# A change to a kernel

A Trainium2 kernel in raw Bass. Each change is traced through the code before it is run; then its result is given, and at the end why.

## The inputs

From the reference program:

~~~python
kernel_name = 'mk_recurrent_d4_jaxref_r8_e7e8e3'
~~~

The reference program's inputs, by name, type and shape:

~~~text
L0_attn_x: float32 [1, 2048, 128]
L0_attn_w_q: float32 [128, 1024]
L0_attn_w_kv: float32 [128, 2048]
L0_attn_w_out: float32 [1024, 128]
L0_ffn_w_gate: int32 [384, 128]
L0_ffn_w_up: int32 [384, 128]
L0_ffn_w_down: int32 [128, 384]
L1_attn_Wq: float32 [256, 128]
L1_attn_Wkv_down: float32 [64, 128]
L1_attn_Wk_up: float32 [256, 64]
L1_attn_Wv_up: float32 [256, 64]
L1_attn_Wo: float32 [128, 256]
L1_ffn_wqkv: float32 [2, 128, 1536]
L1_ffn_q_scale: float32 [2, 64]
L1_ffn_k_scale: float32 [2, 64]
L1_ffn_wo: float32 [2, 512, 128]
L1_ffn_ln_g: float32 [2, 128]
L1_ffn_ln_b: float32 [2, 128]
L1_ffn_w1: float32 [2, 128, 682]
L1_ffn_b1: float32 [2, 682]
L1_ffn_w2: float32 [2, 341, 128]
L1_ffn_b2: float32 [2, 128]
L2_attn_rby: float32 [3]
L2_attn_Wq: float32 [128, 128]
L2_attn_bq: float32 [128]
L2_attn_Wk: float32 [128, 128]
L2_attn_bk: float32 [128]
L2_attn_Wv: float32 [128, 128]
L2_attn_bv: float32 [128]
L2_attn_Wo: float32 [128, 128]
L2_attn_bo: float32 [128]
L2_attn_ln_gamma: float32 [128]
L2_attn_ln_beta: float32 [128]
L2_ffn_w1_w: float32 [512, 128]
L2_ffn_w1_s: float32 [512]
L2_ffn_w2_w: float32 [512, 128]
L2_ffn_w2_s: float32 [512]
L2_ffn_h1_w: float32 [512, 512]
L2_ffn_h1_s: float32 [512]
L2_ffn_h2_w: float32 [512, 512]
L2_ffn_h2_s: float32 [512]
L2_ffn_w3_w: float32 [128, 512]
L2_ffn_w3_s: float32 [128]
L3_attn_lnq_s: float32 [128]
L3_attn_lnq_b: float32 [128]
L3_attn_Wq: float32 [128, 1024]
L3_attn_bq: float32 [1024]
L3_attn_lnk_s: float32 [128]
L3_attn_lnk_b: float32 [128]
L3_attn_Wk: float32 [128, 1024]
L3_attn_bk: float32 [1024]
L3_attn_lnv_s: float32 [128]
L3_attn_lnv_b: float32 [128]
L3_attn_Wv: float32 [128, 1024]
L3_attn_bv: float32 [1024]
L3_attn_Wo: float32 [1024, 128]
L3_attn_bo: float32 [128]
L3_attn_lnm_s: float32 [128]
L3_attn_lnm_b: float32 [128]
L3_attn_W1: float32 [128, 256]
L3_attn_b1: float32 [256]
L3_attn_W2: float32 [256, 128]
L3_attn_b2: float32 [128]
L3_ffn_gamma_x: float32 [128]
L3_ffn_gamma_slot: float32 [128]
L3_ffn_slot_embeds: float32 [8, 64, 128]
L3_ffn_w1: float32 [128, 512]
L3_ffn_w2: float32 [512, 128]
~~~

## The kernel

This version passes the check below. Parts that the changes do not touch are left out, as marked.

~~~python
from contextlib import ExitStack
import numpy as np
import concourse.bass as bass
from concourse import mybir
F32 = mybir.dt.float32
F32R = mybir.dt.float32r
BF16 = mybir.dt.bfloat16
I32 = mybir.dt.int32
ACT = mybir.ActivationFunctionType
ALU = mybir.AluOpType
AX = mybir.AxisListType
P = 128
T = 2048
NT = T // P
D = 128
BANK = 512
KC = 512
NEG = -1.0e30
class Queue:
    def __init__(self, nc, engine, name):
        self.e = engine
        self.sem = nc.alloc_semaphore("done_" + name)
        self.count = 0
        self.seen = {}
    def done(self, ins):
        ins.then_inc(self.sem, 1)
        self.count += 1
        return (self.sem, self.count)
    def wait(self, *tickets):
        for t in tickets:
            if t is not None and self.seen.get(t[0].num, 0) < t[1]:
                self.e.wait_ge(t[0], t[1])
                self.seen[t[0].num] = t[1]
class Loads:
    def __init__(self, nc, name):
        self.sem = nc.alloc_semaphore("loaded_" + name)
        self.count = 0
    def add(self, ins):
        ins.then_inc(self.sem, 16)
        self.count += 16
    def all(self):
        return (self.sem, self.count)
class Core:
    def __init__(self, nc, ctx):
# ... lines 45 to 49 left out
        self.pool = Queue(nc, nc.gpsimd, "pool")
        self.sp = Queue(nc, nc.sync, "sp")
        self.loads = Loads(nc, "all")
        self.stores = Loads(nc, "out")
        self.queues = [self.pe, self.act, self.dve, self.pool, self.sp]
        self.sides = [Loads(nc, f"side{d}") for d in range(2)]
        self.transfers = [self.loads, self.stores] + self.sides
        self.counts = [q.sem for q in self.queues + self.transfers]
    def barrier(self):
        for l in self.transfers:
            if l.count:
                self.sp.wait(l.all())
        nums = [s.num for s in self.counts]
        assert nums == list(range(nums[0], nums[0] + len(nums)))
        self.nc.all_engine_barrier(sems_to_clear=range(nums[0], nums[0] + len(nums)))
        for q in self.queues:
            q.count = 0
            q.seen = {}
        for l in self.transfers:
            l.count = 0
    def load(self, out, in_, queue=None):
        q = queue or self.sp
        self.loads.add(q.e.dma_start(out, in_))
def free(ap):
    return ap.bitcast(F32)
class Attention:
    def __init__(self, core, psum, name, heads, hd, causal=False, last_key_mask=False, scale=1.0):
# ... lines 77 to 89 left out
        self.row = 64 if self.wide else 96
        self.rows = P if self.wide else 96
        self.psum = psum
        self.vbias = [None, None]
        ctx, nc = core.ctx, core.nc
        sb = lambda n, s, d=F32: ctx.enter_context(nc.sbuf_tensor(name + "_" + n, s, d))
        G = self.G
        self.Ka = [[sb(f"Ka{d}{h}", [P, T], F32R) for h in range(G)] for d in range(2)]
        self.Kb = [[sb(f"Kb{d}{h}", [P, T], F32R) for h in range(G)] for d in range(2)] if self.wide else self.Ka
        self.Qa = [sb(f"Qa{h}", [P, 2 * BANK], F32R) for h in range(G)]
        self.Qb = [sb(f"Qb{h}", [P, 2 * BANK], F32R) for h in range(G)] if self.wide else self.Qa
        self.V = [sb(f"V{d}", [P, NT, G, self.M]) for d in range(2)]
        self.W = [sb(f"weights{i}", [P, 1024]) for i in range(4)]
        self.wsum = [sb(f"wsum{i}", [P, 1024]) for i in range(2)] if self.wide else None
        self.Wo = [sb(f"Wo{d}", [P, G // 2, 258]) for d in range(2)]
        self.OT = [sb(f"OT{i}", [P, self.QC]) for i in range(2)]
        self.stage = [sb(f"stage{i}", [P, BANK]) for i in range(2)]
        self.part = [sb(f"part{i}", [P, G, self.qt, T // KC]) for i in range(2)]
        self.negmax = [sb(f"negmax{i}", [P, G, self.qt]) for i in range(2)]
        self.rden = [sb(f"rden{i}", [P, 2]) for i in range(2)]
        self.arrived = core.sides
        self.scaled = None if self.wide else [sb(f"scaled{i}", [P, 2, D]) for i in range(2)]
    def once(self):
        c = self.c
        dve, pool = c.dve, c.pool
        zero, one = self.stage
        z = dve.done(dve.e.memset(zero[:, :], 0.0))
        z1 = dve.done(dve.e.memset(one[:, :], 1.0))
        dve.wait(z, z1)
        lo = self.row
        for t in [k for side in self.Kb for k in side] + self.Qb:
            for b in range(t.shape[1] // BANK):
                f = dve.done(dve.e.tensor_copy(t[lo:P, b * BANK:(b + 1) * BANK], zero[lo:P, :]))
        dve.wait(f)
        for t in [k for side in self.Kb for k in side]:
            for b in range(T // BANK):
                dve.done(dve.e.tensor_copy(t[lo:lo + 1, b * BANK:(b + 1) * BANK], one[lo:lo + 1, :]))
        for d in range(2):
            v = pool.done(pool.e.memset(self.V[d][:, :, :, :], 0.0))
            w = pool.done(pool.e.memset(self.Wo[d][:, :, :], 0.0))
            if not self.wide:
                pool.wait(v)
                pool.done(pool.e.memset(self.V[d][:, :, :, self.hd:self.hd + 1], 1.0))
                dve.wait(w)
                for h in range(self.G):
                    r = h * self.M + self.hd
                    dve.done(dve.e.tensor_copy(self.Wo[d][:, h // 2, 129 * (h % 2) + 128:129 * (h % 2) + 129], c.ident[:, r:r + 1]))
        c.barrier()
    def begin(self, banks):
        self.banks = banks
        self.bankread = [()] * len(banks)
        self.bank = -1
        self.staged = [(), ()]
        self.k = 0
        self.mxread = [None, None]
        self.mxn = 0
        self.qfree = {}
        self.kmade = {}
        self.qmade = {}
        self.vmade = {}
        self.s = 0
        self.chunks = 0
        self.exped, self.used, self.summed = {}, {}, {}
        self.otcopied, self.otread = {}, {}
        self.accw = {}
        self.turned_read = None
        self.un = 0
        self.rread = [None, None]
        self.units = []
        self.kused = None
        self.vread = {}
    def take(self):
        self.bank = (self.bank + 1) % len(self.banks)
        self.Y = self.banks[self.bank]
        self.c.pe.wait(*self.bankread[self.bank])
    def release(self, *readers):
        self.bankread[self.bank] = readers
    def fetch(self, side, g):
        c = self.c
        c.sp.wait((c.pe.sem, c.pe.count), (c.dve.sem, c.dve.count), (c.act.sem, c.act.count))
        self.load(side, g)
    def fetched(self, side):
        self.c.pe.wait(self.arrived[side].all())
        self.prepare(side)
    def prepare(self, side):
        pass
    def split(self, side, h, which, b, staged, i):
# ... lines 177 to 179 left out
        R = self.rows
        dve.wait(staged)
        high = None
        if which == 0:
            s = slice(b * BANK, (b + 1) * BANK)
            Xa = self.Ka[side][h]
            before = self.kfree
        else:
            s = slice(b % 2 * BANK, b % 2 * BANK + BANK)
            Xa = self.Qa[h]
            before = self.qfree.get(b % 2)
        dve.wait(before)
        hi = dve.done(dve.e.tensor_copy(Xa[0:R, s], st[0:R, :]))
        dve.wait(hi)
        if self.wide and which == 0:
            act.wait(staged, before)
            high = act.done(act.e.activation(self.Kb[side][h][0:64, s], st[0:64, :], ACT.Copy))
            last = dve.done(dve.e.tensor_tensor(Xa[64:P, s], st[64:P, :], free(Xa[64:P, s]), ALU.subtract))
        elif self.wide:
            last = dve.done(dve.e.tensor_tensor(self.Qb[h][0:64, s], st[0:64, :], free(Xa[0:64, s]), ALU.subtract))
        else:
            q = slice(32, 64) if which == 0 else slice(64, 96)
            c.pool.wait(hi, staged, (c.pool.sem, c.pool.count))
            last = c.pool.done(c.pool.e.tensor_tensor(Xa[q, s], st[q, :], free(Xa[q, s]), ALU.subtract))
        self.staged[i] = (last, high)
        if which == 0:
# ... lines 206 to 208 left out
    def product(self, side, h, which, b, part):
        c = self.c
        w, src, K = self.proj(side, h, which)[part]
        self.take()
        s = slice(b * BANK, (b + 1) * BANK)
        return c.pe.done(c.pe.e.matmul(self.Y[0:self.rows, :], w[0:K, 0:self.rows], src[0:K, s], start=True, stop=True))
    def project(self, side, h, which, b):
        c = self.c
        def plain():
            made = self.product(side, h, which, b, 0)
            scale, bias = self.affine(side, h, which)
            i = self.k % 2
            self.k += 1
            st = self.stage[i]
            c.act.wait(made, *self.staged[i])
            got = c.act.done(c.act.e.activation(st[0:self.rows, :], self.Y[0:self.rows, :], ACT.Identity, scale=scale, bias=bias))
            self.release(got)
            self.split(side, h, which, b, got, i)
        return [plain]
    def vunit(self, side, b):
        c = self.c
        pe, act = c.pe, c.act
        hd, G = self.hd, self.G
        src, K = self.vsrc()
        self.take()
        for j in range(4):
            kt = 4 * b + j
            o = self.Y[:, j * P:j * P + G * hd]
            mm = pe.e.matmul(o, src[0:K, kt * P:(kt + 1) * P], self.Wv[side][0:K, 0:G * hd], start=True, stop=self.vbias[side] is None)
            if self.vbias[side] is not None:
                mm = pe.e.matmul(o, c.onerow[:, 0:P], self.vbias[side][:, 0:G * hd], start=False, stop=True)
        made = pe.done(mm)
        act.wait(made, self.vread.get(side))
        view = self.Y.rearrange("p (t x) -> p t x", t=4)[:, :, 0:G * hd].rearrange("p t (h d) -> p t h d", h=G)
        t = act.done(act.e.activation(self.V[side][:, 4 * b:4 * b + 4, :, 0:hd], view, ACT.Copy))
        self.release(t)
        self.vmade[side] = t
    def pieces(self, ch):
        out = []
        for h in range(self.G):
            for j in range(self.qt):
                n = (ch * self.qt + j) // 4 + 1 if self.causal else T // KC
                out += [(h, j, p, n) for p in range(n)]
        return out
    def columns(self, ch, j=0):
        return ch * self.QC % (2 * BANK) + j * P
    def piece(self, side, ch, slot, h, j, p, n):
# ... lines 256 to 259 left out
        ps = self.psum.MX[:, i * BANK:(i + 1) * BANK]
# ... lines 261 to 267 left out
        K = self.rows
# ... lines 269 to 271 left out
        made = c.pe.done(mm)
        c.dve.wait(made)
        self.mxread[i] = c.dve.done(c.dve.e.tensor_reduce(self.part[slot][:, h, j, p:p + 1], ps, AX.X, ALU.max))
    def maxima(self, ch, slot):
        n = (ch * self.qt) // 4 + 1 if self.causal else T // KC
        dve = self.c.dve
        dve.wait(*self.mxread)
        self.maxed = dve.done(dve.e.tensor_reduce(self.negmax[slot][:, :, :], self.part[slot][:, :, :, 0:n], AX.X, ALU.max, negate=True))
# ... lines 280 to 287 left out
        made = c.pe.done(mm)
# ... lines 289 to 299 left out
        self.shifted = (first, second)
    def scores(self, side, ch, kt, s, between=()):
        c = self.c
        G, QC = self.G, self.QC
        buf = self.psum.S[:, (s % 2) * 1024:(s % 2) * 1024 + 1024]
        between = list(between)
        c.pe.wait(self.exped.get(s - 2), *(self.shifted if kt == 0 else ()), *self.kmade.get((side, kt // 4), ()))
        kk = slice(kt * P, (kt + 1) * P)
        a = self.columns(ch)
# ... lines 309 to 329 left out
        c.act.wait(made, *self.used.get(s - 4, ()))
        self.exped[s] = c.act.done(c.act.e.activation(self.W[s % 4][:, :], buf, ACT.Exp, scale=self.scale))
    def sums(self, s, kt, n):
        pool = self.c.pool
        if not self.wide or kt == 0:
            return ()
        acc = self.wsum[n % 2]
        a = self.W[(s - 1) % 4] if kt == 1 else acc
        pool.wait(self.exped[s], self.summed.get(s - 1), self.otread.get(n - 2))
        self.summed[s] = pool.done(pool.e.tensor_tensor(acc[:, :], a[:, :], self.W[s % 4][:, :], ALU.add))
        if kt == 1:
            self.used[s - 1] += (self.summed[s],)
        return (self.summed[s],)
    def values(self, side, kt, nk, s, n, between=()):
        c = self.c
        G, QC, M = self.G, self.QC, self.M
        O = self.psum.O
# ... lines 347 to 357 left out
        if kt == nk - 1:
            c.act.wait(t, self.otread.get(n - 2))
            self.otcopied[n] = c.act.done(c.act.e.activation(self.OT[n % 2][:, :], O[:, 0:QC], ACT.Copy))
    def unit(self, side, ch, n, s, j, half):
        c = self.c
        dve, acc = c.dve, c.SACC
        self.take()
        Y = self.Y
        tile = ch * self.qt + j
        c.pe.wait(self.otcopied[n], self.summed.get(s))
        mm = c.pe.e.matmul(Y[:, 0:258], self.OT[n % 2][:, j * P:(j + 1) * P], self.Wo[side][:, half, :], start=True, stop=True)
        if self.wide:
            for i in range(2):
                mm = c.pe.e.matmul(Y[:, 258 + i:259 + i], self.wsum[n % 2][:, i * self.QC + j * P:i * self.QC + (j + 1) * P], c.ones[:, 0:1], start=True, stop=True)
        made = self.otread[n] = c.pe.done(mm)
# ... lines 373 to 380 left out
        else:
            two = self.scaled[self.un % 2]
            c.act.wait(t, self.rread[self.un % 2])
            for x in range(2):
                read = c.act.done(c.act.e.activation(two[:, x, :], Y[:, 129 * x:129 * x + 128], ACT.Copy, scale=r[:, x:x + 1]))
            c.pool.wait(read, self.accw.get(tile))
            for x in range(2):
# ... lines 388 to 392 left out
    def qblock(self, side, b):
        return [u for h in range(self.G) for u in self.project(side, h, 1, b)]
    def keys(self, side):
        return [u for b in range(T // BANK) for h in range(self.G) for u in self.project(side, h, 0, b)]
    def preparation(self, side, ch, slot):
        per = BANK // self.QC
        pieces = [[lambda a=a: self.piece(side, ch, slot, *a) for a in self.pieces(ch) if a[0] == h] for h in range(self.G)]
        out = []
        if ch % per == 0:
            queries = [self.project(side, h, 1, ch // per) for h in range(self.G)]
            out += queries.pop(0)
        else:
            queries = []
        for h in range(self.G):
            if queries:
                out += queries.pop(0)
            out += pieces[h]
        return out + [lambda: self.maxima(ch, slot)]
    def first(self):
        self.begin([self.psum.Y] + [self.psum.bank(i) for i in range(4)])
        self.kfree = None
        self.fetch(0, 0)
        self.fetched(0)
        for f in self.keys(0) + self.qblock(0, 0) + [lambda b=b: self.vunit(0, b) for b in range(4)]:
            f()
        for a in self.pieces(0):
            self.piece(0, 0, 0, *a)
        self.maxima(0, 0)
        self.shift(0, 0)
        self.c.barrier()
    def stretch(self, plan):
        self.begin([self.psum.Y])
        self.shifted = ()
        G, per = self.G, BANK // self.QC
        for at, (side, nxt) in enumerate(plan):
            other = 1 - side
            steps = []
            for ch in range(self.nchunk):
                nk = (ch + 1) * self.qt if self.causal else NT
                steps += [(ch, kt, nk) for kt in range(nk)]
            self.kfree = self.kused
            ahead = []
            if nxt is not None:
                ahead = [lambda: self.fetched(other)] + self.keys(other) + [lambda b=b: self.vunit(other, b) for b in range(4)]
            last = len(steps) if self.causal else sum(1 for ch, kt, nk in steps if ch < self.nchunk - per)
# ... lines 438 to 440 left out
            for i, (ch, kt, nk) in enumerate(steps):
# ... lines 442 to 444 left out
                nside = side if ch + 1 < self.nchunk else other
                more = ch + 1 < self.nchunk or nxt is not None
                if kt == 0:
                    todo = self.preparation(nside, nch, (n + 1) % 2) if more else []
                    total, due, turn = len(todo), max(2, nk - 2), None
                between = []
                while todo and (len(todo) > total - total * (kt + 1) // due or kt + 1 >= due):
                    between.append(todo.pop(0))
                    if not todo:
                        turn = kt + 1
                for f in between[:1]:
                    f()
                keep = 2 if len(between) > 3 or self.wide and len(between) == 2 else 1
                late = between[1 + keep:]
                between = between[1:1 + keep]
                if i + 1 < len(steps):
                    self.scores(side, steps[i + 1][0], steps[i + 1][1], s + 1, between)
                elif nxt is not None and at + 1 < len(plan):
                    self.scores(other, 0, 0, s + 1, between)
                else:
                    for f in between:
                        f()
                if begun is None and not self.units and nxt is not None:
                    begun = i + 5
                    self.fetch(other, nxt)
                if begun is not None and i >= begun:
                    want = min(len(ahead) + done, -(-(i - begun + 1) * (len(ahead) + done) // (last - begun - 1)))
                    while done < want and ahead:
                        ahead.pop(0)()
                        done += 1
                if kt == turn:
                    self.shift(nch, (n + 1) % 2)
                self.values(side, kt, nk, s, n, late)
                if self.units and (nk <= 8 or kt % 2):
                    self.unit(*self.units.pop(0))
                if kt == nk - 1:
# ... lines 481 to 488 left out
    def run(self):
        self.first()
        if self.groups > 2:
            with self.c.nc.Fori(0, self.groups // 2 - 1) as i:
                self.stretch([(0, i * 2 + 1), (1, i * 2 + 2)])
        self.stretch([(0, self.groups - 1), (1, None)])
class RotaryAttention(Attention):
    def __init__(self, core, psum, io):
# ... lines 497 to 499 left out
        sb = lambda n, s, d=F32: ctx.enter_context(nc.sbuf_tensor("L0_" + n, s, d))
# ... lines 501 to 527 left out
    def proj(self, side, h, which):
        return [(self.w[side][h][which], self.c.XNT, P), (self.wturned[side][h][which], self.c.XNT, P)]
# ... lines 530 to 532 left out
        def straight():
            made = self.product(side, h, which, b, 0)
            c.dve.wait(made, *self.staged[which])
            t = c.dve.done(c.dve.e.tensor_tensor(self.stage[which][:, :], self.Y, self.cosT[:, s], ALU.mult))
            self.release(t)
        def turned():
            made = self.product(side, h, which, b, 1)
            c.dve.wait(made, self.turned_read)
            t = c.dve.done(c.dve.e.tensor_tensor(self.turned[:, :], self.Y, self.sinT[:, s], ALU.mult))
            self.release(t)
            c.dve.wait(t)
            st = self.stage[which]
            c.dve.wait(t)
            got = self.turned_read = c.dve.done(c.dve.e.tensor_tensor(st[:, :], st[:, :], self.turned[:, :], ALU.add))
            self.split(side, h, which, b, got, which)
        return [straight, turned]
    def vsrc(self):
        return self.c.XNT, P
class LatentAttention(Attention):
    def __init__(self, core, psum, io):
# ... lines 553 to 555 left out
        sb = lambda n, s, d=F32: ctx.enter_context(nc.sbuf_tensor("L1_" + n, s, d))
# ... lines 557 to 569 left out
    def load(self, side, g):
        io = self.io
        load = lambda o, i: self.arrived[side].add(self.c.nc.sync.dma_start(o, i))
        for h in range(2):
            for third in range(3):
                s = slice(32 * third, 32 * third + 32)
                load(self.w[side][h][0][0:64, s], io["L1_attn_Wk_up"][:, bass.ds(g * 64 + h * 32, 32)])
                load(self.w[side][h][1][:, s], io["L1_attn_Wq"][:, bass.ds(g * 64 + h * 32, 32)])
            load(self.Wo[side][h * 64:h * 64 + 32, 0, 129 * h:129 * h + 128], io["L1_attn_Wo"][bass.ds(g * 64 + h * 32, 32), :])
        load(self.Wv[side][:, :], io["L1_attn_Wv_up"][:, bass.ds(g * 64, 64)])
    def proj(self, side, h, which):
        return [(self.w[side][h][which], (self.latent, self.c.XNT)[which], (64, P)[which])]
    def affine(self, side, h, which):
        return 1.0, 0.0
    def vsrc(self):
        return self.latent, 64
class NarrowAttention(Attention):
    def __init__(self, core, psum, io, factor, xp):
# ... lines 588 to 590 left out
        sb = lambda n, s, d=F32: ctx.enter_context(nc.sbuf_tensor("L2_" + n, s, d))
# ... lines 592 to 600 left out
    def load(self, side, g):
        io = self.io
        load = lambda o, i: self.arrived[side].add(self.c.nc.sync.dma_start(o, i))
        for x, n in enumerate("kq"):
            W = io["L2_attn_W" + n][:, bass.ds(g * 32, 32)].rearrange("p (h d) -> p h d", h=4)
# ... lines 606 to 615 left out
    def prepare(self, side):
        c = self.c
        c.dve.wait(self.arrived[side].all())
        t = c.dve.done(c.dve.e.tensor_scalar(self.qbias[side][:, :], self.bias[side][:, 1, :], self.factor[0:96, :], None, ALU.mult))
        c.act.wait(t)
    def proj(self, side, h, which):
        return [(self.w[side][:, which, h, :], self.xp, P)]
    def affine(self, side, h, which):
        if which:
            return self.factor[0:96, :], self.qbias[side][:, h:h + 1]
        return 1.0, self.bias[side][:, 0, h:h + 1]
    def vsrc(self):
        return self.xp, P
class NormedAttention(Attention):
    def __init__(self, core, psum, io, srcs):
        super().__init__(core, psum, "L3", 16, 64, last_key_mask=True)
        c, nc, ctx = core, core.nc, core.ctx
        self.io, self.srcs = io, srcs
        sb = lambda n, s, d=F32: ctx.enter_context(nc.sbuf_tensor("L3_" + n, s, d))
        self.w = [[[sb(f"w{d}{h}{x}", [P, P]) for x in "kq"] for h in range(2)] for d in range(2)]
        self.Wv = [sb(f"Wv{d}", [P, P]) for d in range(2)]
        self.bias = [sb(f"bias{d}", [P, 2, 2]) for d in range(2)]
        self.qbias = [sb(f"qbias{d}", [P, 2]) for d in range(2)]
        self.vbias = [sb(f"bv{d}", [1, P]) for d in range(2)]
        self.smax = 1.0 / float(D) ** 0.5
        self.once()
# ... lines 642 to 655 left out
    def prepare(self, side):
        c = self.c
        c.dve.wait(self.arrived[side].all())
        t = c.dve.done(c.dve.e.tensor_scalar(self.qbias[side][:, :], self.bias[side][:, 1, :], self.smax, None, ALU.mult))
        c.act.wait(t)
    def proj(self, side, h, which):
        return [(self.w[side][h][which], self.srcs[which], P)]
    def affine(self, side, h, which):
        if which:
            return self.smax, self.qbias[side][:, h:h + 1]
        return 1.0, self.bias[side][:, 0, h:h + 1]
    def vsrc(self):
        return self.srcs[2], P
class Psum:
    def __init__(self, nc, ctx):
        self.all = ctx.enter_context(nc.psum_tensor("banks", [P, 8 * BANK], F32))
        self.S = self.all[:, 0:4 * BANK]
        self.MX = self.all[:, 4 * BANK:6 * BANK]
        self.O = self.all[:, 6 * BANK:7 * BANK]
        self.Y = self.all[:, 7 * BANK:8 * BANK]
    def bank(self, i):
        return self.all[:, i * BANK:(i + 1) * BANK]
# ... lines 678 to 693 left out
class Norm:
    def __init__(self, core, name, n=NT):
        nc, ctx = core.nc, core.ctx
        self.c = core
        self.n = n
        sb = lambda x, s: ctx.enter_context(nc.sbuf_tensor(name + "_" + x, s, F32))
        self.stats = sb("stats", [P, n, 6])
        self.mv = sb("mv", [P, n, 2])
        self.a = sb("a", [P, n])
        self.b = sb("b", [P, n])
        self.rstd = sb("rstd", [P, n])
    def run(self, src, dst, eps=1e-5, ready=(), readers=()):
        dve = self.c.dve
        dve.wait(*ready)
# ... lines 708 to 718 left out
        return out
def to_features(core, psum, src, dst, made, scale=1.0, bias=0.0):
    pe, act = core.pe, core.act
    read = [None] * 2
    for b in range(4):
        ps = psum.bank(b % 2)
        pe.wait(read[b % 2], made[4 * b + 3])
        for j in range(4):
            m = pe.e.transpose(ps[:, j * P:(j + 1) * P], src[:, 4 * b + j, :], core.ident[:, :])
        m = pe.done(m)
        act.wait(m)
        read[b % 2] = act.done(act.e.activation(dst[:, b * BANK:(b + 1) * BANK], ps, ACT.Identity, scale=scale, bias=bias))
    return read[1]
def quantized_ffn(core, psum, io):
    nc = core.nc
    pe, act, dve = core.pe, core.act, core.dve
    with ExitStack() as ctx:
        sb = lambda n, s, d=F32: ctx.enter_context(nc.sbuf_tensor("F0_" + n, s, d))
        H = 384
# ... lines 738 to 748 left out
        read = [None] * 8
# ... lines 750 to 773 left out
def transformer_gate(core, psum, io):
    nc = core.nc
    pe, act, dve, pool = core.pe, core.act, core.dve, core.pool
    HEADS, HID = 8, 341
    HT = [(0, 128), (128, 128), (256, 85)]
    with ExitStack() as ctx:
        sb = lambda n, s, d=F32: ctx.enter_context(nc.sbuf_tensor("F1_" + n, s, d))
# ... lines 781 to 799 left out
        V = sb("V", [P, 5, BANK])
# ... lines 801 to 819 left out
        pool.done(pool.e.memset(kT[:, :, :, :], 0.0))
        core.sp.wait(core.loads.all())
        core.barrier()
        for l in range(2):
# ... lines 824 to 836 left out
            t = [pool.done(pool.e.memset(x, 0.0)) for x in (kT[:, :, :, 0:P], V[:, 0, :], xs[:, 0, :], carry[:, :])]
            core.sp.wait(core.loads.all())
            core.barrier()
            with nc.Fori(0, 4) as c:
# ... lines 841 to 880 left out
                A, B, C = (ssq[:, i, :, :, :] for i in range(3))
# ... lines 882 to 884 left out
                def chain(ins):
                    t = dve.done(ins)
                    dve.wait(t)
                    return t
# ... lines 889 to 897 left out
                def rotate(i, x):
                    v = qn[x][i]
                    over = lambda y, w=64: y.to_broadcast([P, HEADS, w])
                    chain(dve.e.tensor_tensor(v[:, :, :], v[:, :, :], ssq[:, 0, i, x, :].rearrange("p (h a) -> p h a", a=1).to_broadcast([P, HEADS, 64]), ALU.mult))
                    r = rot[x]
                    dve.wait(rread[x])
                    dve.done(dve.e.tensor_tensor(r[:, :, 0:32], v[:, :, 32:64], over(tab[:, i, 2 * x + 1:2 * x + 2, 0:32], 32), ALU.mult))
                    m = dve.done(dve.e.tensor_tensor(r[:, :, 32:64], v[:, :, 0:32], over(tab[:, i, 2 * x + 1:2 * x + 2, 32:64], 32), ALU.mult))
                    dve.wait(m)
                    m = dve.done(dve.e.tensor_tensor(v[:, :, :], v[:, :, :], over(tab[:, i, 2 * x:2 * x + 1, :]), ALU.mult))
                    pool.wait(m)
                    rread[x] = turned[x, i] = pool.done(pool.e.tensor_tensor(v[:, :, :], v[:, :, :], r[:, :, :], ALU.add))
# ... lines 910 to 915 left out
                def keys(i):
                    ps = psum.bank(4)
                    pe.wait(free4[0], turned[1, i])
                    for j in range(4):
                        m = pe.e.transpose(ps[:, j * P:(j + 1) * P], qn[1][i][:, 2 * j:2 * j + 2, :].rearrange("p h d -> p (h d)"), core.ident[:, :])
                    m = pe.done(m)
                    act.wait(m)
                    ps = ps.rearrange("p (j t) -> p j t", j=4)
                    s = slice((1 + i) * P, (2 + i) * P)
                    act.done(act.e.activation(kT[0:64, :, 0, s], ps[0:64, :, :], ACT.Copy))
                    kmade[i] = free4[0] = act.done(act.e.activation(kT[64:P, :, 1, s], ps[64:P, :, :], ACT.Copy))
                def queries(i):
                    ps = psum.bank(4)
                    pe.wait(free4[0], turned[0, i])
                    for j in range(4):
                        m = pe.e.transpose(ps[:, j * P:(j + 1) * P], qn[0][i][:, 2 * j:2 * j + 2, :].rearrange("p h d -> p (h d)"), core.ident[:, :])
                    m = pe.done(m)
                    act.wait(m, qused[i % 2])
                    qmade[i] = free4[0] = act.done(act.e.activation(qT[i % 2][:, :, :], ps.rearrange("p (j t) -> p j t", j=4), ACT.Copy))
                def softmax(v):
                    i, hs = v // 2, slice(4 * (v % 2), 4 * (v % 2) + 4)
                    S = S4[:, (v % 2) * 1024:(v % 2) * 1024 + 1024]
# ... lines 938 to 953 left out
                def turn(v):
                    S = S4[:, (v % 2) * 1024:(v % 2) * 1024 + 1024]
                    pe.wait(expd[v])
                    for x in range(8):
                        m = pe.e.transpose(S[:, x * P:(x + 1) * P], wts[v % 2][:, x // 2, x % 2 * P:(x % 2 + 1) * P], core.ident[:, :])
                    m = wread[v] = pe.done(m)
                    dve.wait(m, pvread[v - 2] if v > 1 else None)
                    copied[v] = dve.done(dve.e.tensor_copy(wT[v % 2][:, :, :].rearrange("p a b -> p (a b)"), S))
                    bufread[v % 2] = (copied[v],)
# ... lines 963 to 979 left out
                def turn_heads(i):
                    ps = psum.bank(6)
                    pe.wait(free4[1], free4[2])
                    for j in range(4):
                        m = pe.e.transpose(ps[:, j * P:(j + 1) * P], o[i % 2][:, j * P:(j + 1) * P], core.ident[:, :])
                    m = oused[i % 2] = pe.done(m)
                    act.wait(m, oTused[i % 2])
                    oTmade[i] = free4[2] = act.done(act.e.activation(oT[i % 2][:, :], ps, ACT.Copy))
                def join_heads(i):
                    ps = psum.bank(7)
                    pe.wait(oTmade[i], free4[3])
                    for j in range(4):
                        m = pe.e.matmul(ps[:, 0:P], oT[i % 2][:, j * P:(j + 1) * P], wo[:, j, :], start=j == 0, stop=j == 3)
                    m = oTused[i % 2] = pe.done(m)
                    dve.wait(m)
                    xnew[i] = free4[3] = dve.done(dve.e.tensor_tensor(xs[:, 1 + i, :], xs[:, 1 + i, :], ps[:, 0:P], ALU.add))
# ... lines 996 to 1078 left out
def ternary_ffn(core, psum, io):
    nc = core.nc
    pe, act, dve = core.pe, core.act, core.dve
    with ExitStack() as ctx:
        sb = lambda n, s, d=F32: ctx.enter_context(nc.sbuf_tensor("F2_" + n, s, d))
        H = 512
# ... lines 1085 to 1104 left out
        read = [None] * 8
# ... lines 1106 to 1145 left out
def attention2(core, psum, io):
    nc, ctx = core.nc, core.ctx
    pe, act, dve, pool = core.pe, core.act, core.dve, core.pool
    sb = lambda n, s, d=F32: ctx.enter_context(nc.sbuf_tensor("A2_" + n, s, d))
# ... lines 1150 to 1157 left out
    def chain(ins):
        t = dve.done(ins)
        dve.wait(t)
        return t
# ... lines 1162 to 1174 left out
    with ExitStack() as tmp:
        st = lambda n, s, d=F32: tmp.enter_context(nc.sbuf_tensor("A2p_" + n, s, d))
# ... lines 1177 to 1201 left out
        read = [None] * 2
# ... lines 1203 to 1212 left out
        core.ctx = own
        NarrowAttention(core, psum, io, factor, xp).run()
        core.ctx = ctx
    with ExitStack() as own:
        core.ctx = own
        rows = own.enter_context(nc.sbuf_tensor("A2_rows", [P, 3, D], F32))
# ... lines 1219 to 1222 left out
        A = core.SACC
# ... lines 1224 to 1227 left out
        made = n.run(lambda i: xpt[:, i, :], lambda i: A[:, i, :], eps=f[:, 3:4])
# ... lines 1229 to 1231 left out
        core.ctx = ctx
def attention3(core, psum, io):
    nc, ctx = core.nc, core.ctx
    pe, act, dve, pool = core.pe, core.act, core.dve, core.pool
    sb = lambda n, s, d=F32: ctx.enter_context(nc.sbuf_tensor("A3_" + n, s, d))
# ... lines 1237 to 1240 left out
    core.lastq = ctx.enter_context(nc.sbuf_tensor("lastq", [P, 2, P], BF16))
    core.lastk = ctx.enter_context(nc.sbuf_tensor("lastk", [P, 2, P], BF16))
    core.load(core.lastq[:, :, :], io["last_q"].bitcast(BF16))
    core.load(core.lastk[:, :, :], io["last_k"].bitcast(BF16))
    with ExitStack() as own:
        core.ctx = own
        srcs = [core.XNT] + [own.enter_context(nc.sbuf_tensor(f"A3_src{i}", [P, T], F32)) for i in range(2)]
        with ExitStack() as inner:
            core.ctx = inner
            z = inner.enter_context(nc.sbuf_tensor("A3_z", [P, NT, D], F32))
# ... lines 1251 to 1258 left out
        core.ctx = own
        NormedAttention(core, psum, io, srcs).run()
        core.ctx = ctx
    with ExitStack() as own:
        core.ctx = own
        st = lambda n, s, d=F32: own.enter_context(nc.sbuf_tensor("A3m_" + n, s, d))
        rows = st("rows", [P, 2, D])
        core.load(rows[:, 0, :], io["L3_attn_bo"].partition_broadcast(P))
        core.load(rows[:, 1, :], io["L3_attn_b2"].partition_broadcast(P))
        W1, W2, b1 = st("W1", [P, 256]), st("W2", [P, 2, P]), st("b1", [P, 2])
        core.load(W1[:, :], io["L3_attn_W1"])
        core.load(W2[:, :, :], io["L3_attn_W2"].rearrange("(j p) d -> p j d", p=P))
        with nc.allow_non_contiguous_dma("256 biases"):
            core.load(b1[:, :], io["L3_attn_b1"].rearrange("(j p) -> p j", p=P))
        z, yT, u = st("z", [P, NT, D]), st("yT", [P, T]), st("u", [P, 2, 2, BANK])
        H = core.SACC
        over = lambda i, n=NT: rows[:, i:i + 1, :].to_broadcast([P, n, D])
        dve.wait(core.loads.all())
        t = dve.done(dve.e.tensor_tensor(H[:, :, :], H[:, :, :], core.XN[:, :, :], ALU.add))
# ... lines 1278 to 1280 left out
        made = n.run(lambda i: H[:, i, :], lambda i: z[:, i, :], ready=(t,))
        to_features(core, psum, z, yT, made, scale=gains[:, 6:7], bias=gains[:, 7:8])
# ... lines 1283 to 1287 left out
        read = [None] * 8
        uread = [None] * 2
        for c in range(4):
            s = slice(c * BANK, (c + 1) * BANK)
            for j in range(2):
                b0 = 2 + (2 * c + j) % 4
# ... lines 1294 to 1307 left out
        core.ctx = ctx
def rms_rows(core, src, dst, sq, ss, gain, n, ready=()):
    act, dve = core.act, core.dve
    dve.wait(*ready)
    t = dve.done(dve.e.tensor_tensor(sq[:, 0:n, :], src, src, ALU.mult))
    dve.wait(t)
    t = dve.done(dve.e.tensor_reduce(ss[:, 0, 0:n], sq[:, 0:n, :], AX.X, ALU.add))
# ... lines 1315 to 1331 left out
    for i in range(n):
        t = dve.done(dve.e.scalar_tensor_tensor(dst[:, i, :], src[:, i, :], ss[:, 0, i:i + 1], gain, ALU.mult, ALU.mult))
    return t
def soft_moe(core, psum, io):
    nc = core.nc
    pe, act, dve, pool = core.pe, core.act, core.dve, core.pool
    NS = 4
    with ExitStack() as ctx:
        sb = lambda n, s, d=F32: ctx.enter_context(nc.sbuf_tensor("F3_" + n, s, d))
        xr = sb("xr", [P, NT, 129])
        xrT = sb("xrT", [P, T])
        se = sb("se", [P, NS, D])
        seT = sb("seT", [P, BANK])
        gain = sb("gain", [P, 2, D])
        sq = sb("sq", [P, NT, D])
        ss = sb("ss", [P, 3, NT])
        w1, w2 = sb("w1", [P, BANK]), sb("w2", [P, NS, D])
        tokmax = sb("tokmax", [P, NT])
        slotpart = sb("slotpart", [P, NS, 4])
        slotmax = sb("slotmax", [P, NS])
        rows = sb("rows", [1, T + BANK])
        E = [sb(f"E{i}", [P, BANK]) for i in range(2)]
        rden = sb("rden", [P, NT])
        slots = sb("slots", [P, NS, D])
        slotsT = sb("slotsT", [P, BANK])
        hid = sb("hid", [P, NS, BANK])
        proc = sb("proc", [P, NS, 129])
        Ct = [sb(f"C{i}", [P, NS, BANK]) for i in range(2)]
        core.load(se[:, :, :], io["L3_ffn_slot_embeds"].rearrange("(a e) t d -> (e t) a d", a=NS))
        core.load(gain[:, 0, :], io["L3_ffn_gamma_x"].partition_broadcast(P))
        core.load(gain[:, 1, :], io["L3_ffn_gamma_slot"].partition_broadcast(P))
        core.load(w1[:, :], io["L3_ffn_w1"])
        core.load(w2[:, :, :], io["L3_ffn_w2"].rearrange("(j p) d -> p j d", p=P))
        pool.done(pool.e.memset(xr[:, :, 128:129], 1.0))
        pool.done(pool.e.memset(proc[:, :, 128:129], 1.0))
        a = rms_rows(core, core.XN[:, :, :], xr[:, :, 0:128], sq, ss, gain[:, 0, :], NT, ready=(core.loads.all(),))
        dve.wait(a)
        b = rms_rows(core, se[:, :, :], se, sq, ss, gain[:, 1, :], NS)
        core.barrier()
        for i in range(5):
            src = (lambda j: xr[:, 4 * i + j, 0:128]) if i < 4 else (lambda j: se[:, j, :])
            for j in range(4):
                m = pe.e.transpose(psum.bank(i)[:, j * P:(j + 1) * P], src(j), core.ident[:, :])
            m = pe.done(m)
            act.wait(m)
            act.done(act.e.activation(xrT[:, i * BANK:(i + 1) * BANK] if i < 4 else seT[:, :], psum.bank(i), ACT.Copy))
        core.barrier()
        read = [None] * 8
        for i in range(NT):
            b0 = i % 4
            pe.wait(read[b0])
            m = pe.done(pe.e.matmul(psum.bank(b0), xrT[:, i * P:(i + 1) * P], seT[:, :], start=True, stop=True))
            dve.wait(m)
            t = read[b0] = dve.done(dve.e.tensor_reduce(tokmax[:, i:i + 1], psum.bank(b0), AX.X, ALU.max, negate=True))
        for i in range(NS):
            for j in range(4):
                b0 = (4 * i + j) % 4
                pe.wait(read[b0])
                m = pe.done(pe.e.matmul(psum.bank(b0), seT[:, i * P:(i + 1) * P], xrT[:, j * BANK:(j + 1) * BANK], start=True, stop=True))
                dve.wait(m)
                t = read[b0] = dve.done(dve.e.tensor_reduce(slotpart[:, i, j:j + 1], psum.bank(b0), AX.X, ALU.max))
        dve.wait(t)
        t = dve.done(dve.e.tensor_reduce(slotmax[:, :], slotpart[:, :, :], AX.X, ALU.max, negate=True))
        pe.wait(t)
        for i in range(NT + NS):
            src = tokmax[:, i:i + 1] if i < NT else slotmax[:, i - NT:i - NT + 1]
            m = pe.e.matmul(psum.all[0:1, i * P:(i + 1) * P], src, core.ident[:, :], start=True, stop=True)
        m = pe.done(m)
        act.wait(m)
        act.done(act.e.activation(rows[:, :], psum.all[0:1, 0:T + BANK], ACT.Copy))
        core.barrier()
        read = [None] * 8
        eread = [None] * 2
        for i in range(NT):
            b0 = 4 + i % 2
            pe.wait(read[b0])
            pe.e.matmul(psum.bank(b0), xrT[:, i * P:(i + 1) * P], seT[:, :], start=True, stop=False)
            m = pe.done(pe.e.matmul(psum.bank(b0), core.onerow[:, 0:P], rows[:, T:T + BANK], start=False, stop=True))
            act.wait(m, eread[i % 2])
            t = read[b0] = act.done(act.e.activation(E[i % 2][:, :], psum.bank(b0), ACT.Exp))
            pe.wait(t)
            for j in range(NS):
                m = pe.e.matmul(psum.bank(j)[:, 0:129], E[i % 2][:, j * P:(j + 1) * P], xr[:, i, :], start=i == 0, stop=i == NT - 1)
            eread[i % 2] = pe.done(m)
        dve.wait(eread[1])
        for j in range(NS):
            t = dve.done(dve.e.reciprocal(rden[:, j:j + 1], psum.bank(j)[:, 128:129]))
            dve.wait(t)
            t = dve.done(dve.e.tensor_scalar(slots[:, j, :], psum.bank(j)[:, 0:128], rden[:, j:j + 1], None, ALU.mult))
        pe.wait(t)
        for j in range(NS):
            m = pe.e.transpose(psum.bank(0)[:, j * P:(j + 1) * P], slots[:, j, :], core.ident[:, :])
        m = pe.done(m)
        act.wait(m)
        t = act.done(act.e.activation(slotsT[:, :], psum.bank(0), ACT.Copy))
        pe.wait(t)
        for j in range(NS):
            m = pe.done(pe.e.matmul(psum.bank(1 + j), w1[:, j * P:(j + 1) * P], slotsT[:, :], start=True, stop=True))
            act.wait(m)
            t = act.done(act.e.activation(hid[:, j, :], psum.bank(1 + j), ACT.Gelu))
        pe.wait(t)
        for q in range(NS):
            for j in range(NS):
                m = pe.e.matmul(psum.bank(5)[:, q * P:(q + 1) * P], hid[:, j, q * P:(q + 1) * P], w2[:, j, :], start=j == 0, stop=j == NS - 1)
        m = pe.done(m)
        act.wait(m)
        act.done(act.e.activation(proc[:, :, 0:128], psum.bank(5).rearrange("p (q d) -> p q d", q=NS), ACT.Copy))
        core.barrier()
        read = [None] * 8
        cread = [None] * 2
        n = 0
        for c in range(4):
            s = slice(c * BANK, (c + 1) * BANK)
            for j in range(NS):
                b0 = n % 4
                n += 1
                pe.wait(read[b0])
                pe.e.matmul(psum.bank(b0), seT[:, j * P:(j + 1) * P], xrT[:, s], start=True, stop=False)
                m = pe.done(pe.e.matmul(psum.bank(b0), core.onerow[:, 0:P], rows[:, s], start=False, stop=True))
                act.wait(m, cread[c % 2])
                t = read[b0] = act.done(act.e.activation(Ct[c % 2][:, j, :], psum.bank(b0), ACT.Exp))
            pe.wait(t)
            for q in range(4):
                b0 = 4 + q
                y = psum.bank(b0)
                pe.wait(read[b0])
                for j in range(NS):
                    m = pe.e.matmul(y[:, 0:129], Ct[c % 2][:, j, q * P:(q + 1) * P], proc[:, j, :], start=j == 0, stop=j == NS - 1)
                cread[c % 2] = m = pe.done(m)
                i = 4 * c + q
                dve.wait(m)
                r = dve.done(dve.e.reciprocal(rden[:, i:i + 1], y[:, 128:129]))
                dve.wait(r)
                read[b0] = dve.done(dve.e.tensor_scalar(core.GATE[:, i, :], y[:, 0:128], rden[:, i:i + 1], None, ALU.mult))
        act.wait(read[7])
        act.done(act.e.activation(core.GATE[:, :, :], core.GATE[:, :, :], ACT.Silu))
        core.barrier()
def residual(core, ready=()):
    dve, pool = core.dve, core.pool
    dve.wait(*ready)
    for i in range(4):
        s = slice(4 * i, 4 * i + 4)
        m = dve.done(dve.e.tensor_tensor(core.GATE[:, s, :], core.GATE[:, s, :], core.SACC[:, s, :], ALU.mult))
        dve.wait(m)
        t = dve.done(dve.e.tensor_tensor(core.X[:, s, :], core.X[:, s, :], core.GATE[:, s, :], ALU.add))
    return t
def norm_layer(core, psum):
    with ExitStack() as ctx:
        core.ctx, keep = ctx, core.ctx
        n = Norm(core, f"N{core.layer}")
        core.ctx = keep
        made = n.run(lambda i: core.X[:, i, :], lambda i: core.XN[:, i, :])
        to_features(core, psum, core.XN, core.XNT, made)
        core.pool.done(core.pool.e.memset(core.SACC[:, :, :], 0.0))
        core.barrier()
START = 0
def program(nc, io, out, stop=99):
    with ExitStack() as ctx:
        core = Core(nc, ctx)
        psum = Psum(nc, ctx)
        sb = lambda n, s, d=F32: ctx.enter_context(nc.sbuf_tensor(n, s, d))
        core.X = sb("X", [P, NT, D])
        core.XN = sb("XN", [P, NT, D])
        core.XNT = sb("XNT", [P, T])
        core.SACC = sb("SACC", [P, NT, D])
        core.GATE = sb("GATE", [P, NT, D])
        core.ident = sb("ident", [P, P])
        core.identb = sb("identb", [P, P], BF16)
        core.ones = sb("ones", [P, 1])
        core.onerow = sb("onerow", [1, P])
        core.load(core.X[:, :, :], io["L0_attn_x"].rearrange("a (t p) d -> p (a t) d", p=P))
        core.load(core.ident[:, :], io["identity"])
        core.dve.wait(core.loads.all())
        core.dve.done(core.dve.e.tensor_copy(core.identb[:, :], core.ident[:, :]))
        core.dve.done(core.dve.e.memset(core.ones[:, :], 1.0))
        core.dve.done(core.dve.e.memset(core.onerow[:, :], 1.0))
        core.barrier()
        def layer(n, gate, attention):
            core.layer = n
            norm_layer(core, psum)
            gate()
            with ExitStack() as own:
                core.ctx = own
                attention()
                residual(core)
                core.barrier()
            core.ctx = ctx
        def attention0():
            core.maskq = core.ctx.enter_context(nc.sbuf_tensor("maskq", [P, 4, BANK], BF16))
            core.maskk = core.ctx.enter_context(nc.sbuf_tensor("maskk", [P, 4, BANK], BF16))
            core.load(core.maskq[:, :, :], io["mask_q"].bitcast(BF16))
            core.load(core.maskk[:, :, :], io["mask_k"].bitcast(BF16))
            RotaryAttention(core, psum, io).run()
        def attention1():
            LatentAttention(core, psum, io).run()
        if START < 1:
            layer(0, lambda: quantized_ffn(core, psum, io), attention0)
        if stop > 1 and START < 2:
            layer(1, lambda: transformer_gate(core, psum, io), attention1)
        if stop > 2 and START < 3:
            layer(2, lambda: ternary_ffn(core, psum, io), lambda: attention2(core, psum, io))
        if stop > 3:
            layer(3, lambda: soft_moe(core, psum, io), lambda: attention3(core, psum, io))
        core.stores.add(nc.sync.dma_start(out.rearrange("a (t p) d -> p (a t) d", p=P), core.X[:, :, :]))
        core.sp.wait(core.stores.all())
def bf16_bits(a):
    return np.ascontiguousarray((a.astype(np.float32).view(np.uint32) >> 16).astype(np.uint16))
# ... lines 1539 to 1578 left out
TURN = ["L0_ffn_w_gate", "L0_ffn_w_up", "L0_ffn_w_down", "L1_attn_Wq", "L1_attn_Wkv_down", "L1_attn_Wk_up",
        "L1_attn_Wv_up", "L1_attn_Wo", "L2_attn_Wq", "L2_attn_Wk", "L2_attn_Wv", "L2_attn_Wo",
        "L2_ffn_w1_w", "L2_ffn_w2_w", "L2_ffn_h1_w", "L2_ffn_h2_w", "L2_ffn_w3_w"]
def kernel(**inputs):
# ... lines 1583 to 1590 left out
    io = {n: nc.dram_tensor(n, a.shape, mybir.dt.from_np(a.dtype), kind="ExternalInput").ap() for n, a in arrays.items()}
    out = nc.dram_tensor("out", (1, T, D), F32, kind="ExternalOutput").ap()
# ... lines 1593 to 1596 left out
~~~

## The check

Each version is built for the chip and then run in the instruction-level simulator with its race detector on. The run must end, and the outputs must be finite and agree with the reference within bounds. A version can fail by a data race, a semaphore race, a deadlock, NaN or inf, wrong values, a read of memory that it has not written, or a refusal by the build. The simulator fills memory that was never written with NaN and refuses most reads of bytes that still belong to an earlier tile.

## Change 1, to the kernel above

~~~diff
--- before.py
+++ after.py
@@ -112,18 +112,24 @@
     def once(self):
         c = self.c
         dve, pool = c.dve, c.pool
+        self.fetch(0, 0)
         zero, one = self.stage
         z = dve.done(dve.e.memset(zero[:, :], 0.0))
         z1 = dve.done(dve.e.memset(one[:, :], 1.0))
-        dve.wait(z, z1)
         lo = self.row
-        for t in [k for side in self.Kb for k in side] + self.Qb:
-            for b in range(t.shape[1] // BANK):
-                f = dve.done(dve.e.tensor_copy(t[lo:P, b * BANK:(b + 1) * BANK], zero[lo:P, :]))
-        dve.wait(f)
-        for t in [k for side in self.Kb for k in side]:
-            for b in range(T // BANK):
-                dve.done(dve.e.tensor_copy(t[lo:lo + 1, b * BANK:(b + 1) * BANK], one[lo:lo + 1, :]))
+        for q, tensors in ((dve, self.Kb[0]), (c.act, self.Kb[1] + self.Qb)):
+            q.wait(z, z1)
+            for rows, src in ((slice(lo, P), zero), (slice(lo, lo + 1), one)):
+                for t in tensors:
+                    if t in self.Qb and src is one:
+                        continue
+                    for b in range(t.shape[1] // BANK):
+                        new, old = t[rows, b * BANK:(b + 1) * BANK], src[rows, :]
+                        if q is dve:
+                            f = dve.done(dve.e.tensor_copy(new, old))
+                        else:
+                            f = c.act.done(c.act.e.activation(new, old, ACT.Copy))
+                q.wait(f)
         for d in range(2):
             v = pool.done(pool.e.memset(self.V[d][:, :, :, :], 0.0))
             w = pool.done(pool.e.memset(self.Wo[d][:, :, :], 0.0))
@@ -411,7 +417,6 @@
     def first(self):
         self.begin([self.psum.Y] + [self.psum.bank(i) for i in range(4)])
         self.kfree = None
-        self.fetch(0, 0)
         self.fetched(0)
         for f in self.keys(0) + self.qblock(0, 0) + [lambda b=b: self.vunit(0, b) for b in range(4)]:
             f()
@@ -1350,6 +1355,8 @@
         slotpart = sb("slotpart", [P, NS, 4])
         slotmax = sb("slotmax", [P, NS])
         rows = sb("rows", [1, T + BANK])
+        halves = [sb(f"rows{i}", [1, T + BANK], F32R) for i in range(2)]
+        one = sb("one", [1, P], F32R)
         E = [sb(f"E{i}", [P, BANK]) for i in range(2)]
         rden = sb("rden", [P, NT])
         slots = sb("slots", [P, NS, D])
@@ -1398,18 +1405,31 @@
             m = pe.e.matmul(psum.all[0:1, i * P:(i + 1) * P], src, core.ident[:, :], start=True, stop=True)
         m = pe.done(m)
         act.wait(m)
-        act.done(act.e.activation(rows[:, :], psum.all[0:1, 0:T + BANK], ACT.Copy))
+        t = act.done(act.e.activation(rows[:, :], psum.all[0:1, 0:T + BANK], ACT.Copy))
+        act.done(act.e.activation(one[:, :], core.onerow[:, :], ACT.Copy))
+        dve.wait(t)
+        t = dve.done(dve.e.tensor_copy(halves[0][:, :], rows[:, :]))
+        dve.wait(t)
+        dve.done(dve.e.tensor_tensor(halves[1][:, :], rows[:, :], free(halves[0][:, :]), ALU.subtract))
         core.barrier()
+        def shifted(ps, by, what, s):
+            pe.e.matmul(ps, by, what, start=True, stop=False)
+            pe.e.matmul(ps, one[:, :], halves[0][:, s], start=False, stop=False)
+            return pe.done(pe.e.matmul(ps, one[:, :], halves[1][:, s], start=False, stop=True))
         read = [None] * 8
         eread = [None] * 2
-        for i in range(NT):
+        def weights(i):
             b0 = 4 + i % 2
             pe.wait(read[b0])
-            pe.e.matmul(psum.bank(b0), xrT[:, i * P:(i + 1) * P], seT[:, :], start=True, stop=False)
-            m = pe.done(pe.e.matmul(psum.bank(b0), core.onerow[:, 0:P], rows[:, T:T + BANK], start=False, stop=True))
+            m = shifted(psum.bank(b0), xrT[:, i * P:(i + 1) * P], seT[:, :], slice(T, T + BANK))
             act.wait(m, eread[i % 2])
-            t = read[b0] = act.done(act.e.activation(E[i % 2][:, :], psum.bank(b0), ACT.Exp))
-            pe.wait(t)
+            read[b0] = act.done(act.e.activation(E[i % 2][:, :], psum.bank(b0), ACT.Exp))
+        weights(0)
+        for i in range(NT):
+            made = read[4 + i % 2]
+            if i + 1 < NT:
+                weights(i + 1)
+            pe.wait(made)
             for j in range(NS):
                 m = pe.e.matmul(psum.bank(j)[:, 0:129], E[i % 2][:, j * P:(j + 1) * P], xr[:, i, :], start=i == 0, stop=i == NT - 1)
             eread[i % 2] = pe.done(m)
@@ -1439,18 +1459,18 @@
         core.barrier()
         read = [None] * 8
         cread = [None] * 2
-        n = 0
+        def combine(c):
+            for j in range(NS):
+                pe.wait(read[j])
+                m = shifted(psum.bank(j), seT[:, j * P:(j + 1) * P], xrT[:, c * BANK:(c + 1) * BANK], slice(c * BANK, (c + 1) * BANK))
+                act.wait(m, cread[c % 2])
+                read[j] = act.done(act.e.activation(Ct[c % 2][:, j, :], psum.bank(j), ACT.Exp))
+        combine(0)
         for c in range(4):
-            s = slice(c * BANK, (c + 1) * BANK)
-            for j in range(NS):
-                b0 = n % 4
-                n += 1
-                pe.wait(read[b0])
-                pe.e.matmul(psum.bank(b0), seT[:, j * P:(j + 1) * P], xrT[:, s], start=True, stop=False)
-                m = pe.done(pe.e.matmul(psum.bank(b0), core.onerow[:, 0:P], rows[:, s], start=False, stop=True))
-                act.wait(m, cread[c % 2])
-                t = read[b0] = act.done(act.e.activation(Ct[c % 2][:, j, :], psum.bank(b0), ACT.Exp))
-            pe.wait(t)
+            made = read[NS - 1]
+            if c < 3:
+                combine(c + 1)
+            pe.wait(made)
             for q in range(4):
                 b0 = 4 + q
                 y = psum.bank(b0)
~~~

### Trace

1. The diff, in order.
   - `once`: adds `self.fetch(0, 0)` as the first action. This issues the side-0 weight DMAs on `c.sp` and increments `arrived[0]` by 16 each.
   - `once`: the constant rows `lo:P` of `Kb` and `Qb` are split between dve (`Kb[0]`) and act (`Kb[1] + Qb`). Sources are `zero` and `one`.
   - `first`: `self.fetch(0, 0)` is removed. `fetched(0)` stays.
   - `soft_moe`: new SBUF `halves[0..1]` [1, 2560] F32R and `one` [1, 128] F32R. `rows` is split into high and low parts before a barrier.
   - `soft_moe`: `shifted` replaces two matmuls by three, and `weights(i)` runs one tile ahead on banks 4 and 5.
   - `soft_moe`: `combine(c)` runs one block ahead on banks 0 to 3 and `Ct`.

2. Does the moved fetch touch only bytes that `once` leaves alone? `fetch` runs `c.sp.wait((c.pe.sem, c.pe.count), (c.dve.sem, c.dve.count), (c.act.sem, c.act.count))`, then `self.load(side, g)`. The wait covers only work issued earlier, and pool is not in it. In `LatentAttention.load` with side 0 and g 0, the h loop gives:
   - h=0: `self.Wo[0][0:32, 0, 0:128]`.
   - h=1: `self.Wo[0][64:96, 0, 129:257]`.
   
   Other destinations are `w[0][h][0][0:64, ...]`, `w[0][h][1]` and `Wv[0]`.

3. Next in `once`, the pool queue at d=0 issues `pool.e.memset(self.V[d][:, :, :, :], 0.0)` and then `w = pool.done(pool.e.memset(self.Wo[d][:, :, :], 0.0))`. The second writes all 128 partitions and all 258 columns of `Wo[0]`, which includes both rectangles of step 2. Could a pool wait stand between them? `pool.wait(v)` occurs only after both memsets, in the branch `if not self.wide`, and names pool's own V memset. No `pool.wait(self.arrived[0].all())` is printed anywhere in `once`. The DMA side does not wait for pool either, since the memset's ticket does not exist when `fetch` computes its waits.

4. Does the closing `c.barrier()` help? It makes `sp` wait on `l.all()` for every transfer, so DMAs and memsets are both finished after it. Both accesses lie before it, so it orders neither against the other. In the old order the memset came before that barrier and the fetch in `first` came after it, so the barrier separated the two. The move removes exactly this separation. Program order across sp and pool means nothing, as the engines have independent streams (the Trainium skill, big-picture page). Work that follows a DMA is ordered after it by a wait for its completion semaphore, and no such wait stands before the memset.

5. The rotary layer runs first, and its `load` is in left-out lines, as are most of those of the narrow and normed classes. Their `Wo` destinations cannot be read. The latent layer's load is printed in full and is enough by itself. Where its `__init__` calls `once` is left out. `once` is the method that issues both accesses, so they stand together wherever the call is.

6. Does resetting the counts break `fetched(0)`? After the barrier `arrived[0].count` is 0, so `pe.wait` tests `0 < 0` and emits nothing. The barrier's sp wait already covered the load. The same holds for `prepare`, where dve waits on a zero count. No stale read or hang arises here.

7. The act share of the constant rows: `q.wait(z, z1)` precedes any read of `zero` or `one`. For `Kb[1]` the loop writes rows `lo:P` with zero, then `q.wait(f)` on the last of them, then writes row `lo` with one. `Qb` is skipped in the second round. Start partitions are 64 or 96, and a ScalarE copy into F32R already occurs in `split`. dve and act write different tensors. The membership test `t in self.Qb` depends on how tensor handles compare, which the printed lines do not define; identity would do.

8. Space in `soft_moe`: the new buffers add 2·10240 + 512 = 20992 bytes. The F3 tensors come to about 100 KB with them and the persistent ones to about 42 KB. That is far below 208 KiB.

9. Who writes the new operands? `rows` by act (ticket t), `halves[0]` by dve after `dve.wait(t)`, `halves[1]` after a second wait, and `one` by act from `onerow`, set in `program`. A barrier then precedes every `shifted`. high + low keeps nearly all of the fp32 value, so the shift loses little. Each group starts with `start=True` in its own bank and ends with `stop=True`.

10. `weights`, first trip: weights(0) gives read[4], made = read[4], weights(1) uses bank 5 and E[1], and PE waits made. Middle i=7: made = read[5], and weights(8) waits read[4] (exp 6) and eread[0] (matmuls of 6), both issued earlier. Last i=15: no new weights, eread[1] is set and dve waits on it. Banks 0 to 3 accumulate separately from 4 and 5.

11. `combine`, c=0: made = read[3] is captured before combine(1) replaces it. combine(1) writes Ct[1] with cread None. At c=1, combine(2) writes Ct[0] after cread[0], set at c=0, q=3. At c=3 nothing is added and made is the exp of block 3. Every wait names earlier work, so no cycle appears. `act.wait(read[7])` still names the last `GATE` write.

12. Weighing: the soft_moe rewrite holds. The fault is the unordered pair of writes to `Wo[0]`, DMA against pool memset, in the latent attention's `once`. It is independent of timing for a detector that follows orderings. If the memset landed last, the weights of group 0 would be zeroed and values would be wrong, but the race is met first. The forecast is a data race on `Wo[0]`.

Verdict before the run: it fails with a data race (chance of passing: 4 in 100).

### Result

The version failed with a data race.

~~~text
RaceCondition: Single-core race (core 0)
WRITE(L0_wt00k) without proper synchronization with prior op WRITE(L0_wt00k) which is Pool instruction #6, but this WRITE is only synchronized with Pool instructions through #5. The current op is SDMA packets on HWDGE queue of SP (qSPDynamicHW) engines 0,1,2,3,4,5,6,7,8,9,10,11,12,13,14,15 (#10 on engine 0).
Prior Instruction I-359 :  PL Memset out=[dt.float32@L0_wt00k_set:[[128, 128], [1, 128]]] mode=Const constant=0  update:S[done_pool]++1
Current Instruction I-368 :  SP DMACopy out=[dt.float32@L0_wt00k_set:[[128, 128], [1, 16]]] in=[dt.float32@L0_attn_w_kv_set+16:[[2048, 128], [1, 16]]] queue=qSPDynamicHW mode=Copy oob_is_err=True cce_op=AluOpType.bypass single_packet=False ant_dge_precooked=True  update:S[loaded_side0]+=16
~~~

## Trying a fix

Step 2 noted that `fetch` leaves pool out, but the trace stopped at `Wo[0]`. The message names `L0_wt00k`, likely the turned key weight of side 0, head 0: Pool instruction #6, a memset over its 128 columns, comes before a 16-column DMA counted on `loaded_side0`, which is synchronized only through Pool #5. That memset is likely in the left-out rotary `__init__`, before `once`. The added `self.fetch(0, 0)` now precedes the barrier that used to separate them. `fetch` waits for pe, dve and act only. The later `Wo[0]` memset is the same slip in printed lines. The repair is to issue the pool memsets first and make sp wait for pool's current count. Doing so ahead of the constant-row copies keeps the early fetch beside them; fetching at the end of `once` would wait for all those copies.

~~~diff
--- before.py
+++ after.py
@@ -113,9 +113,20 @@
         c = self.c
         dve, pool = c.dve, c.pool
-        self.fetch(0, 0)
         zero, one = self.stage
         z = dve.done(dve.e.memset(zero[:, :], 0.0))
         z1 = dve.done(dve.e.memset(one[:, :], 1.0))
         lo = self.row
+        for d in range(2):
+            v = pool.done(pool.e.memset(self.V[d][:, :, :, :], 0.0))
+            w = pool.done(pool.e.memset(self.Wo[d][:, :, :], 0.0))
+            if not self.wide:
+                pool.wait(v)
+                pool.done(pool.e.memset(self.V[d][:, :, :, self.hd:self.hd + 1], 1.0))
+                dve.wait(w)
+                for h in range(self.G):
+                    r = h * self.M + self.hd
+                    dve.done(dve.e.tensor_copy(self.Wo[d][:, h // 2, 129 * (h % 2) + 128:129 * (h % 2) + 129], c.ident[:, r:r + 1]))
+        c.sp.wait((pool.sem, pool.count))
+        self.fetch(0, 0)
         for q, tensors in ((dve, self.Kb[0]), (c.act, self.Kb[1] + self.Qb)):
             q.wait(z, z1)
@@ -131,14 +142,4 @@
                             f = c.act.done(c.act.e.activation(new, old, ACT.Copy))
                 q.wait(f)
-        for d in range(2):
-            v = pool.done(pool.e.memset(self.V[d][:, :, :, :], 0.0))
-            w = pool.done(pool.e.memset(self.Wo[d][:, :, :], 0.0))
-            if not self.wide:
-                pool.wait(v)
-                pool.done(pool.e.memset(self.V[d][:, :, :, self.hd:self.hd + 1], 1.0))
-                dve.wait(w)
-                for h in range(self.G):
-                    r = h * self.M + self.hd
-                    dve.done(dve.e.tensor_copy(self.Wo[d][:, h // 2, 129 * (h % 2) + 128:129 * (h % 2) + 129], c.ident[:, r:r + 1]))
         c.barrier()
     def begin(self, banks):
~~~

The sp wait covers the earlier pool memset of `L0_wt00k` and both `Wo` memsets; `fetch` adds the dve column copies. What follows in `once` writes only `Kb` and `Qb`, which the printed load does not touch. No wait names later work, and no space is added. The remaining risk is a left-out constructor line that writes side-0 weights after `once`, or a second fault in `soft_moe` that the first race hid. Neither shows in the printed lines. Chance of passing: 84 in 100.

The patched version passed the check.

The run confirms that the load ordered behind Pool's earlier work and both `Wo` memsets passes in the simulator; the patched version was not run on a chip. It cures the fault, with somewhat more order than needed: the fetch now also waits for the `V` memsets, which the printed load does not touch, so that overlap is given up. That the `L0_wt00k` memset stands in the constructor was a guess at left-out lines.

## Why change 1 failed

The deciding rule comes from the Trainium skill's architecture overview: engines run independently and synchronize only through semaphores. A DMA on SP's queue is therefore ordered after a Pool write only if SP has waited on a Pool ticket that covers it, or on work that was itself ordered after that write, as a barrier arranges. Before the change `c.barrier()` at the end of `once`, with the fetch in `first`, protected these lines. A chip would be exposed too, because a memset landing after the DMA zeroes loaded weights. No run shows how often this happens.

The trace in hindsight. The class and mechanism were right, but the pair was not the reported one. Step 2 held the deciding fact, "pool is not in it", and step 4's barrier argument carries over.

Step 12 is false in "The forecast is a data race on `Wo[0]`": the first reported pair lies in the first attention layer, whose `load` step 5 had set aside as left out.

The latent `Wo[0]` overlap of steps 2 and 3 is real by the printed lines, but no run reported it. The patched version lacks it: both `Wo` memsets precede `c.sp.wait((pool.sem, pool.count))`. Its pass also settles, for the simulator, the `soft_moe` checks of steps 8 to 11.

To carry over. When a DMA load is moved ahead of a barrier, list every engine that writes its destination before that barrier, constructor memsets included. Check that the issuing queue is ordered after those writes, by a wait on each engine or through another engine that has waited for it; here Pool was the one missing from `fetch`. Check also for writes to the destination that are issued after the load in its new place, such as the `Wo` memsets: these must be moved ahead of the load and waited for, or must themselves wait for it where they are meant to follow it.
